# Post-norm transformer layer: grouped-query attention and ternary-weight gated feed-forward

A Trainium2 kernel in raw Bass, and a series of changes to it. Each change is traced through the code, then its result is given.

The kernel takes 16 batch entries (chunks) through attention, a layer norm, a ternary-weight gated feed-forward and a second layer norm, with each stage at a fixed slot offset and eight slots per chunk. Every engine runs the same slot sequence: slots 0 to 63 unrolled, four loop iterations of 16 slots, then the remaining slots unrolled. PE does the products and transposes into PSUM, Activation and the vector engine evacuate and normalise them, pool does small elementwise work, and SP moves data between HBM and SBUF. Counted semaphores order all cross-engine accesses, with `Step.count` giving the value to await for a chunk. Three short PSUM banks are shared by many stages through `BANK_TABLE`, and `use_short` waits for the release of a bank's previous user.

## The inputs

The reference program's inputs, by name, type and shape:

~~~text
L0_attn_x: float32 [16, 256, 256]
L0_attn_Wqkv: float32 [256, 384]
L0_attn_bqkv: float32 [384]
L0_attn_Wout: float32 [256, 256]
L0_attn_bout: float32 [256]
L0_ffn_w_gate_up: float32 [2048, 256]
L0_ffn_w_proj: float32 [256, 1024]
~~~

## The kernel

This version passes the check below. Parts that the changes do not touch are left out, as marked.

~~~python
from contextlib import ExitStack
import concourse.bass as bass
from concourse import mybir
ALU = mybir.AluOpType
ACT = mybir.ActivationFunctionType
AX = mybir.AxisListType
F32 = mybir.dt.float32
F32R = mybir.dt.float32r
BF16 = mybir.dt.bfloat16
P = 128
B, S, D = 16, 256, 256
H, G, HD = 16, 4, 16
KV = G * HD
F = 4 * D
TT = S // P
DT = D // P
FT = F // P
Q_GROUP = 64
BLOCK = 32
LN_EPS = 1e-5
RMS_EPS = 2.0 ** -23
SLOTS = 8
LOAD_X = 0
X_T = 1
PROJ_Q = 2
PROJ_K = 4
SAVE_Q = 2
STACK_QK = 3
STACK_REST = 8
MAX0 = 9
PROJ_V = 7
SHIFT_T = (13, 17)
EXP0 = 15
PV0 = 16
PV_NORM = (20, 24)
LOAD_RES = 22
ADD_BOUT = 24
PROJ_O = 26
LN1_APPLY = 28
X1_T = 29
FFN0 = 31
DOWN0 = 33
Y_COPY = 40
TWO_BANKS = SLOTS * (B - 1) + EXP0 + SLOTS
SUM_SQ = 40
LN2_STATS = 42
LN2_APPLY = 48
STORE = 50
X_HIGH = 1
Q_COPY = 2
Q_LOW = 2
V_COPY = 7
SHIFT_SPLIT = (13, 17)
O_ADD = 26
RSTD1 = 27
X1_HIGH = 29
X1_LOW = 30
GATE0 = 31
H0 = 31
H_HIGH0 = 32
H_LOW0 = 32
MEAN_SQ = 40
INV = 40
RSTD2 = 44
SHORT_ORDER = ("max0", "q", "max1", "sq", "k", "shift0", "o", "shift1", "v", "x", "x1")
SHORT_OFFSET = {"v": PROJ_V, "x": X_T, "q": PROJ_Q, "shift0": SHIFT_T[0], "shift1": SHIFT_T[1],
                "o": PROJ_O, "k": PROJ_K, "x1": X1_T, "sq": SUM_SQ}
SHORT_USES = [(m, name) for m in range(SLOTS) for name in SHORT_ORDER
              if name not in SHORT_OFFSET or SHORT_OFFSET[name] % SLOTS == m]
BANK_TABLE = {0: {"max0": 2, "max1": 1, "sq": 0},
              1: {"max0": 0, "max1": 2, "x": 0, "shift1": 1},
              2: {"max0": 2, "max1": 0, "q": 1, "o": 2},
              3: {"max0": 2, "max1": 1},
              4: {"max0": 0, "max1": 2, "k": 1},
              5: {"max0": 2, "max1": 1, "shift0": 0, "x1": 2},
              6: {"max0": 0, "max1": 1},
              7: {"max0": 0, "max1": 1, "v": 0}}
BANK = {(m, name): BANK_TABLE[m][name] for m, name in SHORT_USES}
W_READ = (1, 2, 3, 5, 8, 10, 12, 14, 16, 18, 20, 22)
W_MAKE = 1
W_TURN = (5, 8, 9, 10, 12, 14, 16, 18, 20, 22, 24, 26)
W_LATER = 9
CLOCK_FROM, CLOCK_TO = 2, 30
W_POOL_FROM = 4
LAST = SLOTS * B + STORE
LATE = SLOTS * (B + 1)
LOOP_FROM, BODY = 64, 2 * SLOTS
LOOPS = (SLOTS * B - LOOP_FROM) // BODY
def first_head(c):
    return 8 * (c // 4) + c % 4
def quadrant(g, i):
    return 2 * (g % 2) + i
class Step:
    def __init__(self, b, s, it):
        self.b, self.s, self.it = b, s, it
        self.par = b % 2
    def count(self, per, extra):
        v = per * self.b + extra
        assert self.it is None or v > 0
        return v if self.it is None else self.it * (2 * per) + v
    def count2(self, per, extra):
        v = per * (self.b // 2) + extra
        assert self.it is None or v > 0
        return v if self.it is None else self.it * per + v
    def seq(self):
        return self.b if self.it is None else self.it * 2 + self.b
class Slot:
    def __init__(self, t, it=None):
        self.t, self.it = t, it
    def once(self, offset):
        if (self.t - offset) % SLOTS:
            return None
        return self.chunk(offset)
    def chunk(self, offset):
        b, s = divmod(self.t - offset, SLOTS)
        if self.it is None and not 0 <= b < B:
            return None
        return Step(b, s, self.it)
def wait(eng, sem, value):
    if isinstance(value, int):
        if value > 0:
            eng.wait_ge(sem, value)
    else:
        eng.wait_ge(sem, value)
def run_slots(eng, slot):
    for t in range(LOOP_FROM):
        slot(Slot(t))
    with eng.Fori(0, LOOPS) as it:
        for t in range(BODY):
            slot(Slot(LOOP_FROM + t, it))
    for t in range(LOOP_FROM + BODY * LOOPS, LAST):
        slot(Slot(t))
def keys(n):
    if n.it is None and n.t == PROJ_Q:
        return Step(0, 0, None)
    st = n.once(PROJ_K)
    return st if st and (st.it is not None or st.b) else None
def late(n):
    return n.it is None and n.t >= LATE
def sums_on_dve(st):
    return st.it is None and st.b == B - 1
def previous_use(slot, position, uses):
    for back in range(slot.t + 1):
        earlier = Slot(slot.t - back, slot.it)
        for use in sorted(uses, key=lambda u: -u[1]):
            st = earlier.once(use[0])
            if st and (back or use[1] < position):
                return st, use
    return None
def postln_layer(nc, x, Wqkv, bqkv, Wout, bout, w_gate_up, w_proj, out):
    ctx = ExitStack()
    with ctx:
        def sb(name, shape, dt=F32):
            return ctx.enter_context(nc.sbuf_tensor(name, shape, dt))
        def ps(name, shape, dt=F32):
            return ctx.enter_context(nc.psum_tensor(name, shape, dt))
        def sem(name):
            return ctx.enter_context(nc.semaphore(name))
        NGU = 2 * F // P
        wgu_raw = sb("wgu_raw", [P, NGU, D])
        wp_raw = sb("wp_raw", [P, DT, F])
        PW = 2 * D
        PG = PW // Q_GROUP
# ... lines 164 to 171 left out
        wpT = sb("wpT", [P, FT, D], F32R)
        wqkv = sb("wqkv", [P, DT, D + 2 * KV])
        wo = sb("wo", [P, DT, D])
        bq = sb("bq", [P, DT])
        bq_s = sb("bq_s", [P, DT])
        bkv = sb("bkv", [2 * KV, 1])
        bo = sb("bo", [P, D])
        ident = sb("ident", [P, P])
        ident_bf = sb("ident_bf", [P, P], BF16)
        ones = sb("ones", [P, 1])
# ... lines 182 to 190 left out
        q_dram = nc.dram_tensor("q_dram", [2, 2, D, S], F32)
        k_dram = nc.dram_tensor("k_dram", [2, 2, KV, S], F32)
        SROWS = 4 * HD
        PAD = SROWS + 1
        XROWS = PAD + 2
# ... lines 196 to 201 left out
        NB = S // BLOCK
# ... lines 203 to 233 left out
        def short(n, name):
            if name == "k" and n.it is None and n.t == PROJ_Q:
                return short_ps[BANK[X_T, "x"]]
            return short_ps[BANK[SHORT_OFFSET.get(name, n.t) % SLOTS, name]]
# ... lines 238 to 259 left out
        exp_scored, exp_done = sem("exp_scored"), sem("exp_done")
        pv_done, pv_turned = sem("pv_done"), sem("pv_turned")
        den_done, att_done, att_turned = sem("den_done"), sem("att_done"), sem("att_turned")
        bout_added, o_made = sem("bout_added"), sem("o_made")
        r1_done, bn1_done, var1_done, ve1_done, rstd1_done, x1_done = (
            sem("r1_done"), sem("bn1_done"), sem("var1_done"), sem("ve1_done"), sem("rstd1_done"), sem("x1_done"))
# ... lines 266 to 281 left out
        for k in range(0, FT, 2):
            pieces.append((wp_raw[:, :, k * P:(k + 2) * P],
                           w_proj.rearrange("(t p) d -> p t d", p=P)[:, :, k * P:(k + 2) * P], [r * 2 * P + a * P for a in range(2) for r in range(DT)],
                           wpT[:, k:k + 2, :]))
        turn_banks = (ffn_ps, down_ps)
        def alternate(n, st):
            return n.it is None and n.t >= TWO_BANKS and st.s % 2 == 1
        def gate_up_bank(n, st, half):
            return exp_ps[:, half, 0:S] if alternate(n, st) else ffn_ps[:, half, :]
        def piece(n, later):
            return W_READ.index(n.t - later) if n.it is None and n.t - later in W_READ else None
        def turned_piece(n, later):
            return W_TURN.index(n.t - later) if n.it is None and n.t - later in W_TURN else None
        def w_dve_count(c):
            return 3 * min(c, W_POOL_FROM) + max(c - W_POOL_FROM, 0)
        def w_pool_count(c):
            return 2 * min(c, W_POOL_FROM) + 4 * max(c - W_POOL_FROM, 0)
        block = ctx.enter_context(nc.Block())
        @block.sync
        def _(sp):
            sp.dma_start(xn[:, 0], x[0].rearrange("(t p) d -> p t d", p=P)).then_inc(x_loaded[0], 16)
            sp.dma_start(xn[:, 1], x[1].rearrange("(t p) d -> p t d", p=P)).then_inc(x_loaded[1], 16)
            for c in range(W_LATER):
                sp.dma_start(pieces[c][0], pieces[c][1]).then_inc(w_loaded[c], 16)
            def sp_wait(semaphore, value):
                wait(sp, semaphore, value)
                if not isinstance(value, int):
                    sp.sem_inc(sp_waited, 1)
            def stack_queries(st, half):
                for c in range(4):
                    sp.dma_start(
                        q_st[c * HD:(c + 1) * HD, st.par, half * H // 2:(half + 1) * H // 2].bitcast(F32),
                        q_dram[st.par, c // 2, half * D // 2:(half + 1) * D // 2].rearrange("(h d) t -> d h t", d=HD)
                    ).then_inc(q_stacked[half][st.par], 16)
            def stack_keys(st):
                sp_wait(k_saved[st.par], st.count2(16, 16))
                for c in range(4):
                    sp.dma_start(
                        k_st[c * HD:(c + 1) * HD, st.par].bitcast(F32),
                        k_dram[st.par, c % 2].rearrange("(g d) t -> d g t", d=HD)).then_inc(k_stacked[st.par], 16)
            def slot(n):
                if st := keys(n):
                    sp_wait(k_lo, st.count(1, 1))
                    sp_wait(k_stacked[st.par], st.count2(64, 0))
                    sp.dma_start(k_dram[st.par].rearrange("a p t -> p a t"), k_p[:].bitcast(F32)
                                 ).then_inc(k_saved[st.par], 16)
                if st := n.once(LOAD_RES):
                    sp_wait(r1_done, st.count(1, -1))
                    sp.dma_start(res[:, st.par], x[st.seq()].rearrange("(t p) d -> p t d", p=P)
                                 ).then_inc(res_loaded[st.par], 16)
                if st := n.once(STACK_QK):
                    sp_wait(q_saved[st.par], st.count2(16, 16))
                    sp_wait(exp_scored, st.count(8, -12))
                    if st.it is None and st.b == 0:
                        stack_keys(st)
                    stack_queries(st, 0)
                    if st.it is None and st.b == 0:
                        stack_queries(st, 1)
                if n.it is None and n.t == STACK_QK + 1:
                    for g in range(G):
                        for i in range(2):
                            at, row = BLOCK * quadrant(g, i) + HD * (g // 2), HD * (g + 4 * i)
                            sp.dma_start(wo[at:at + HD], Wout.rearrange("(h r) n -> r h n", h=2)[row:row + HD]
                                         ).then_inc(wo_loaded, 16)
                    sp.dma_start(bo[:], bout.partition_broadcast(P)).then_inc(wo_loaded, 16)
                    for c in range(W_LATER, len(pieces)):
                        sp.dma_start(pieces[c][0], pieces[c][1]).then_inc(w_loaded[c], 16)
                if st := n.once(SAVE_Q):
                    sp_wait(q_lo, st.count(1, 1))
                    sp_wait(q_stacked[0][st.par], st.count2(64, 0))
                    sp_wait(q_stacked[1][st.par], st.count2(64, 0))
                    sp.dma_start(q_dram[st.par].rearrange("a (m p) t -> p a m t", p=P), q_p[:].bitcast(F32)
                                 ).then_inc(q_saved[st.par], 16)
                if (st := n.once(LOAD_X)) and not (st.it is None and st.b < 2):
                    sp_wait(xT_made, st.count(1, -1))
                    sp.dma_start(xn[:, st.par], x[st.seq()].rearrange("(t p) d -> p t d", p=P)
                                 ).then_inc(x_loaded[st.par], 16)
                if st := n.once(STORE):
                    sp_wait(y_done, st.count(TT, TT))
                    sp.dma_start(out[st.seq()].rearrange("(t p) d -> p t d", p=P), y_out[st.par]
                                 ).then_inc(stored[st.par], 16)
                if (st := n.once(STACK_REST)) and not (st.it is None and st.b == 0):
                    sp_wait(exp_scored, st.count(8, -8))
                    stack_keys(st)
                    stack_queries(st, 1)
                for half in range(2):
                    if st := n.once(SHIFT_T[half]):
                        sp_wait(shift_split, st.count(2, half + 1))
                        for part in range(2):
                            sp.dma_start(
                                q_st[PAD + part:PAD + part + 1, st.par, half * H // 2:(half + 1) * H // 2, :]
                                .bitcast(F32), shift_p[half][part][:].bitcast(F32)).then_inc(shift_loaded[half], 16)
# ... lines 374 to 377 left out
        def _(pe):
            def products(dst, lhs, rhs, start=True, stop=True):
                pairs = list(zip(lhs, rhs))
                for i, (a, b) in enumerate(pairs):
                    last = pe.matmul(dst, a, b, start=start and i == 0, stop=stop and i == len(pairs) - 1)
                return last
            pe.wait_ge(consts_made, 3)
            def turn_weights(c):
                pe.wait_ge(w_pool, w_pool_count(c + 1))
                if c >= 2:
                    pe.wait_ge(w_ev, c - 1)
                flat = w_hat[:, c % 4].rearrange("p g e -> p (g e)")
                for i, at in enumerate(pieces[c][2]):
                    last = pe.transpose(turn_banks[c % 2][:].rearrange("p a b -> p (a b)").bitcast(BF16)[:, i * P:(i + 1) * P],
                                        flat[:, at:at + P], ident_bf[:])
                last.then_inc(w_tr, 1)
# ... lines 394 to 405 left out
            def use_short(n, name):
                if found := previous_use(n, SHORT_ORDER.index(name), short_users[BANK[n.t % SLOTS, name]]):
                    st, (_, _, released, per, extra) = found
                    wait(pe, released, st.count(per, extra))
                return short(n, name)
            def max_scores(n, st, i):
                if i == 0 and st.s == 0:
                    wait(pe, k_stacked[st.par], st.count2(64, 64))
                if i == 0 and st.s % 4 == 0:
                    wait(pe, q_stacked[st.s // 4][st.par], st.count2(64, 64))
                bank = use_short(n, f"max{i}")
                head = first_head(st.s) + 4 * i
                for t in range(TT):
                    last = pe.matmul(bank[:, t * S:(t + 1) * S], q_st[0:PAD, st.par, head, t * P:(t + 1) * P],
                                     k_st[0:PAD, st.par, st.s % 4, :], start=True, stop=True)
                last.then_inc(max_scored, 1)
            def exp_scores(st):
                wait(pe, shift_loaded[st.s // 4], st.count(32, 32))
                wait(pe, exp_done, st.count(8, st.s))
                for t in range(TT):
                    last = pe.matmul(exp_ps[:, t, :], k_st[:, st.par, st.s % 4, t * P:(t + 1) * P],
                                     q_st[:, st.par, first_head(st.s):first_head(st.s) + 5:4, :], start=True, stop=True)
                last.then_inc(exp_scored, 1)
            def gate_up(n, st):
                wait(pe, x1T_hi, st.count(1, 1))
                if st.it is None and st.b == 0 and st.s == 0:
                    pe.wait_ge(w_ev, len(pieces))
                if alternate(n, st) and n.t - SLOTS < TWO_BANKS and st.s == 1:
                    wait(pe, exp_done, SLOTS * B)
# ... lines 435 to 446 left out
            def down(st):
                wait(pe, h_lo, st.count(8, st.s + 1))
                wait(pe, h_hi, st.count(8, st.s + 1))
                if st.s == 0:
                    wait(pe, y_copied, st.count(1, 0))
                for t in range(TT):
                    for a in range(2):
                        last = pe.matmul(down_ps[:, t, :], h_p[a][:, st.s % 4, t * P:(t + 1) * P], wpT[:, st.s, :],
                                         start=(st.s == 0 and t == 0 and a == 0), stop=(st.s == FT - 1 and a == 1),
                                         skip_group_check=True)
                last.then_inc(down_done, 1)
            def times_v(st):
# ... lines 459 to 461 left out
                for first in (st.s - 3, st.s - 1):
                    for t in range(TT):
                        for s in (first, first + 1):
                            for i in range(2):
                                r = 32 * quadrant(s % 4, i)
                                last = pe.matmul(pv_ps[r:r + 32, s % 4 // 2, :], v_ones[:, st.par, t, s % 4, :],
                                                 probs[:, s, t, i, :], start=(t == 0), stop=(t == TT - 1),
                                                 tile_position=(0, r))
                last.then_inc(pv_done, 1)
            def turn(bank, src, done):
                for i, blk in enumerate(src):
                    last = pe.transpose(bank[:, i * P:(i + 1) * P], blk, ident[:])
                last.then_inc(done, 1)
            def turn_maxima(bank, st, half):
                wait(pe, max_taken, st.count(16, 8 * half + 8))
                pe.transpose(bank[0:H * TT // 2, 0:P], row_max[:, st.par, half * H:(half + 1) * H], ident[:]
                             ).then_inc(shift_turned, 1)
            def keep_clock(n, count):
                if n.it is not None or not CLOCK_FROM <= n.t < CLOCK_TO:
                    return
                turned = sum(at < n.t for at in W_TURN)
                if turned:
                    pe.wait_ge(w_ev, turned - 1)
                for _ in range(count):
                    pe.matmul(turn_banks[turned % 2][:, 0, 0:P], ident[:], ident[:], start=True, stop=True)
            def slot(n):
# ... lines 488 to 510 left out
                if st := n.once(SUM_SQ):
                    bank = use_short(n, "sq")
                    wait(pe, h_summed, st.count(FT - 1, FT - 1))
                    for t in range(TT):
                        last = pe.matmul(bank[:, t:t + 1], sq_sum[:, st.par, t * P:(t + 1) * P], ones[:],
                                         start=True, stop=True)
                    last.then_inc(sq_summed, 1)
                if st := keys(n):
                    bank = use_short(n, "k") if n.t > PROJ_Q else short(n, "k")
                    last = products(bank[:, 0:S], [wqkv[:, k, D:] for k in range(DT)],
                                    [xT[:, k, :] for k in range(DT)])
                    last.then_inc(k_made, 1)
                if st := n.once(SHIFT_T[0]):
                    bank = use_short(n, "shift0")
                    turn_maxima(bank, st, 0)
                if st := n.once(PROJ_O):
                    bank = use_short(n, "o")
                    wait(pe, att_turned, st.count(2, 2))
                    if st.it is None and st.b == 0:
                        pe.wait_ge(wo_loaded, 16 * (2 * G + 1))
                    for t in range(TT):
                        last = products(bank[:, t * D:(t + 1) * D], [attT[:, m, t * P:(t + 1) * P] for m in range(DT)],
                                        [wo[:, m, :] for m in range(DT)])
                    last.then_inc(o_made, 1)
                if st := n.once(SHIFT_T[1]):
                    bank = use_short(n, "shift1")
                    turn_maxima(bank, st, 1)
                keep_clock(n, 2)
                if st := n.once(PROJ_V):
                    bank = use_short(n, "v")
                    wait(pe, k_copied, st.count(1, 1))
                    turn(bank, [kv_f[:, t * P:(t + 1) * P] for t in range(TT)], v_made)
                keep_clock(n, 2)
                if st := n.chunk(DOWN0):
                    down(st)
                if st := n.once(X_T):
                    bank = use_short(n, "x")
                    wait(pe, x_loaded[st.par], st.count2(16, 16))
                    turn(bank, [xn[:, st.par, t, k * P:(k + 1) * P] for k in range(DT) for t in range(TT)], xT_made)
                if (c := turned_piece(n, 0)) is not None:
                    turn_weights(c)
                if st := n.once(X1_T):
                    bank = use_short(n, "x1")
                    wait(pe, x1_done, st.count(TT, TT))
                    turn(bank, [x1[:, st.par, t, k * P:(k + 1) * P] for k in range(DT) for t in range(TT)], x1_turned)
            run_slots(pe, slot)
        @block.scalar
        def _(act):
            act.dma_start(wqkv[:], Wqkv.rearrange("(t p) n -> p t n", p=P)).then_inc(wqkv_loaded, 16)
            with nc.allow_non_contiguous_dma("bias columns"):
                act.dma_start(bq[:], bqkv[0:D].rearrange("(t p) -> p t", p=P)).then_inc(bias_loaded, 16)
                act.dma_start(bkv[:], bqkv[D:].rearrange("(p o) -> p o", o=1)).then_inc(bias_loaded, 16)
            def read_weights(c):
                raw = pieces[c][0]
                act.wait_ge(w_loaded[c], 16)
                if c >= 2:
                    act.wait_ge(w_pool, w_pool_count(c - 1))
                flat = w_bf[:, c % 2].rearrange("p g e -> p (g e)")
                act.activation(flat.rearrange("p (a b) -> p a b", a=2), raw, ACT.Identity).then_inc(w_act, 1)
                act.wait_ge(w_act, 3 * c + 1)
                act.activation(w_abs[:, c % 2].rearrange("p g e -> p (g e)"), flat, ACT.Abs).then_inc(w_act, 1)
                act.activation(w_sign[:, c % 2].rearrange("p g e -> p (g e)"), flat, ACT.Sign).then_inc(w_act, 1)
            def high(dst, src):
                return act.activation(dst, src, ACT.Identity)
            def both(n, name):
                return short(n, name)[:].rearrange("p (k t) -> p k t", k=2)
            def slot(n):
# ... lines 578 to 582 left out
                if st := n.once(LN2_APPLY):
                    wait(act, shift2_done, st.count(1, 1))
                    wait(act, stored[st.par], st.count2(16, 0))
                    for t in range(TT):
                        act.activation(y_out[st.par][:, t, :], r2[:, t, :], ACT.Identity, bias=shift2[:, t:t + 1],
                                       scale=rstd2[:, t:t + 1]).then_inc(y_done, 1)
                if (c := turned_piece(n, 1)) is not None:
                    act.wait_ge(w_tr, c + 1)
                    high(pieces[c][3], turn_banks[c % 2][:].rearrange("p a b -> p (a b)").bitcast(BF16)[:, 0:4 * P]
                         .rearrange("p (k t) -> p k t", k=2)).then_inc(w_ev, 1)
                if st := n.chunk(EXP0):
                    wait(act, exp_scored, st.count(8, st.s + 1))
                    wait(act, pv_done, st.count(2, st.s // 4 - 1))
                    act.activation(probs[:, st.s], exp_ps[:], ACT.Exp).then_inc(exp_done, 1)
                if st := n.once(X_HIGH):
# ... lines 598 to 600 left out
                if st := n.once(Q_COPY):
                    if st.it is None and st.b == 0:
                        act.wait_ge(bias_loaded, 16 * 2)
                        act.activation(bq_s[:], bq[:], ACT.Identity, scale=1.0 / HD).then_inc(bq_scaled, 1)
                        act.wait_ge(bq_scaled, 1)
                    wait(act, q_made, st.count(1, 1))
# ... lines 607 to 615 left out
                if st := keys(n):
                    wait(act, k_made, st.count(1, 1))
                    wait(act, k_lo, st.count(1, 0))
                    wait(act, v_made, st.count(1, 0))
                    if st.it is not None or st.b > 0:
                        wait(act, k_saved[1 - st.par], Step(st.b - 1, 0, st.it).count2(16, 16))
                    act.activation(kv_f[:], short(n, "k")[:, 0:S], ACT.Identity, bias=bkv[:, 0:1])
                    act.activation(k_p[:, 0, :], short(n, "k")[0:KV, 0:S], ACT.Identity, bias=bkv[0:KV, 0:1]
                                   ).then_inc(k_copied, 1)
                if st := n.chunk(H_HIGH0):
                    wait(act, h_done, st.count(8, st.s + 1))
# ... lines 627 to 637 left out
                if st := n.once(X1_HIGH):
                    wait(act, x1_turned, st.count(1, 1))
                    wait(act, ffn_made, st.count(8, -8))
                    high(x1T[0][:, st.par], both(n, "x1")).then_inc(x1T_hi, 1)
                if st := n.once(Y_COPY):
                    wait(act, down_done, st.count(8, 8))
                    wait(act, r2_done, st.count(TT, 0))
                    act.activation(y_sb[:], down_ps[:], ACT.Identity).then_inc(y_copied, 1)
                if st := n.once(LN1_APPLY):
                    wait(act, shift1_done, st.count(1, 1))
                    wait(act, r2_done, st.count(TT, -TT))
                    for t in range(TT):
                        act.activation(x1[:, st.par, t, :], r1[:, t, :], ACT.Identity, bias=shift1[:, t:t + 1],
                                       scale=rstd1[:, t:t + 1]).then_inc(x1_done, 1)
            run_slots(act, slot)
        @block.vector
        def _(dve):
            dve.memset(k_st[SROWS:XROWS].bitcast(F32), 1.0).then_inc(k_ones, 1)
            dve.memset(q_st[SROWS:PAD, 0].bitcast(F32), 0.0).then_inc(q_zeros[0], 1)
            def low(dst, src, hi):
                return dve.tensor_tensor(dst, src, hi.bitcast(F32), ALU.subtract)
            def both(n, name):
                return short(n, name)[:].rearrange("p (k t) -> p k t", k=2)
            def take_maximum(n, st, i):
                wait(dve, max_scored, st.count(16, 2 * st.s + i + 1))
                if st.s == 0 and i == 0:
                    wait(dve, shift_turned, st.count(2, -2))
                head = first_head(st.s) + 4 * i
                dve.tensor_reduce(row_max[:, st.par, head * TT:(head + 1) * TT], short(n, f"max{i}")[:].rearrange("p (t k) -> p t k", t=TT), AX.X, ALU.max
                                  ).then_inc(max_taken, 1)
            def shift_rows(n, st, half):
                src = short(n, f"shift{half}")[0:H * TT // 2, 0:P]
                hi, lo = shift_p[half]
                wait(dve, shift_turned, st.count(2, half + 1))
                wait(dve, shift_loaded[half], st.count(32, 0))
                dve.tensor_scalar(hi[:], src, -1.0, None, ALU.mult).then_inc(shift_hi, 1)
                wait(dve, shift_hi, st.count(2, half + 1))
                dve.scalar_tensor_tensor(lo[:], src, -1.0, hi[:].bitcast(F32), ALU.mult, ALU.subtract
                                         ).then_inc(shift_split, 1)
            def x1_low(n, st):
                wait(dve, x1T_hi, st.count(1, 1))
                low(x1T[1][:, st.par], both(n, "x1"), x1T[0][:, st.par]).then_inc(x1T_lo, 1)
            def tern_weights(c):
                dve.wait_ge(w_act, 3 * c + 3)
                dve.tensor_reduce(w_sum[:], w_abs[:, c % 2], AX.X, ALU.add).then_inc(w_red, 1)
                dve.wait_ge(w_red, 3 * c + 1)
                dve.tensor_scalar(w_scale[:, c % 2], w_sum[:], 1.0 / Q_GROUP, 1e-8, ALU.mult, ALU.max).then_inc(w_red, 1)
                dve.wait_ge(w_red, 3 * c + 2)
                dve.tensor_scalar(w_half[:], w_scale[:, c % 2], 0.5, None, ALU.mult).then_inc(w_red, 1)
                dve.wait_ge(w_red, 3 * c + 3)
                if c >= 4:
                    dve.wait_ge(w_tr, c - 3)
                half = w_half[:].unsqueeze(2).broadcast_to([P, PG, Q_GROUP])
                scale = w_scale[:, c % 2].unsqueeze(2).broadcast_to([P, PG, Q_GROUP])
                hat = w_hat[:, c % 4]
                dve.tensor_tensor(hat, w_abs[:, c % 2], half, ALU.is_gt).then_inc(w_dve, 1)
                if c < W_POOL_FROM:
                    dve.wait_ge(w_dve, 3 * c + 1)
                    dve.tensor_tensor(hat, hat, scale, ALU.mult).then_inc(w_dve, 1)
                    dve.wait_ge(w_dve, 3 * c + 2)
                    dve.tensor_tensor(hat, hat, w_sign[:, c % 2], ALU.mult).then_inc(w_dve, 1)
            def slot(n):
                if st := n.chunk(MAX0):
                    take_maximum(n, st, 0)
                if st := n.once(LN2_STATS):
# ... lines 703 to 705 left out
                    for t in range(TT):
                        dve.scalar_tensor_tensor(r2[:, t, :], y_sb[:, t, :], inv[:, t:t + 1], x1[:, st.par, t, :],
                                                 ALU.mult, ALU.add).then_inc(r2_done, 1)
                    for t in range(TT):
                        wait(dve, r2_done, st.count(TT, t + 1))
# ... lines 711 to 717 left out
                if st := n.chunk(GATE0):
                    wait(dve, tanh_done, st.count(8, st.s + 1))
                    dve.scalar_tensor_tensor(gated[:, st.s % 2, :], tanh[:, st.s % 2, :], 1.0, gate_up_bank(n, st, 1),
                                             ALU.add, ALU.mult).then_inc(gated_done, 1)
                if st := n.chunk(H0):
                    wait(dve, gated_done, st.count(8, st.s + 1))
                    wait(dve, h_lo, st.count(8, st.s - 1))
                    wait(dve, h_squared, st.count(8, st.s - 1))
                    dve.tensor_tensor(h_f[:, st.s % 2, :], gated[:, st.s % 2, :], gate_up_bank(n, st, 0), ALU.mult
                                      ).then_inc(h_done, 1)
                if st := n.once(SHIFT_SPLIT[0]):
                    shift_rows(n, st, 0)
                if (st := n.chunk(H_LOW0)) and st.s and sums_on_dve(st):
                    wait(dve, h_squared, st.count(8, st.s + 1))
                    wait(dve, h_summed, st.count(FT - 1, st.s - 1))
                    dve.tensor_tensor(sq_sum[:, st.par, :], sq_sum[:, st.par, :], h_sq[:, st.s % 2, :], ALU.add
                                      ).then_inc(h_summed, 1)
                if (st := n.once(X1_LOW)) and not late(n):
                    x1_low(n, st)
                if st := n.chunk(MAX0):
                    take_maximum(n, st, 1)
                if (c := piece(n, W_MAKE)) is not None:
                    tern_weights(c)
                if st := n.once(SHIFT_SPLIT[1]):
                    shift_rows(n, st, 1)
                if st := n.once(MEAN_SQ):
                    wait(dve, sq_summed, st.count(1, 1))
                    dve.tensor_scalar(ms[:], short(n, "sq")[:, 0:TT], 1.0 / F, 4.0 * RMS_EPS, ALU.mult, ALU.add
                                      ).then_inc(ms_done, 1)
                for half in range(2):
                    if st := n.once(PV_NORM[half]):
                        wait(dve, pv_done, st.count(2, half + 1))
                        wait(dve, att_done, st.count(2, half))
                        dve.transpose(pvT[:], pv_ps[:].rearrange("p g t -> p (g t)")).then_inc(pv_turned, 1)
                        wait(dve, pv_turned, st.count(2, half + 1))
                        dve.reciprocal(den_r[:], pvT[:].rearrange("p (n e) -> p n e", e=BLOCK)[:, :, HD]
                                       ).then_inc(den_done, 1)
                        wait(dve, den_done, st.count(2, half + 1))
                        wait(dve, att_turned, st.count(2, half))
                        dve.tensor_tensor(
                            attB[:].rearrange("p (b g d) -> p g b d", b=NB, g=2),
                            pvT[:].rearrange("p (g b e) -> p g b e", g=2, b=NB)[:, :, :, 0:HD],
                            den_r[:].rearrange("p (g b) -> p g b", g=2).unsqueeze(3).broadcast_to([P, 2, NB, HD]),
                            ALU.mult).then_inc(att_done, 1)
                        wait(dve, att_done, st.count(2, half + 1))
                        wait(dve, o_made, st.count(1, 0))
                        dve.transpose(attT[:, half, :], attB[:]).then_inc(att_turned, 1)
                if st := keys(n):
                    wait(dve, k_copied, st.count(1, 1))
                    low(k_p[:, 1, :], kv_f[0:KV, :], k_p[:, 0, :]).then_inc(k_lo, 1)
                if st := n.once(V_COPY):
                    wait(dve, v_made, st.count(1, 1))
                    wait(dve, pv_done, st.count(2, -2))
                    v = short(n, "v")[:, 0:TT * P].rearrange("p (t r g d) -> p t r g d", t=TT, r=2, g=G)
                    for t in range(TT):
                        last = dve.tensor_copy(v_ones[:, st.par, t, :, 0:HD], v[:, t, 1])
                    last.then_inc(v_copied, 1)
                if st := n.once(O_ADD):
                    wait(dve, o_made, st.count(1, 1))
                    wait(dve, bout_added, st.count(1, 1))
                    wait(dve, x1_done, st.count(TT, 0))
                    dve.tensor_tensor(r1[:], both(n, "o"), res[:, st.par], ALU.add).then_inc(r1_done, 1)
                    wait(dve, r1_done, st.count(1, 1))
# ... lines 781 to 788 left out
        def _(pool):
            pool.memset(ident[:], 0.0).then_inc(consts_made, 1)
            pool.memset(ones[:], 1.0)
            pool.memset(minus_half[:], -0.5)
            pool.memset(minus_one[:], -1.0)
            pool.memset(ln_eps[:], LN_EPS)
            pool.memset(v_ones[:], 1.0)
            pool.wait_ge(consts_made, 1)
            pool.affine_select(out=ident[:], in_=ident[:], compare_op=ALU.not_equal, fill=1.0, base=0,
                               pattern=[[-1, P]], channel_multiplier=1).then_inc(consts_made, 1)
            pool.wait_ge(consts_made, 2)
            pool.tensor_copy(ident_bf[:], ident[:]).then_inc(consts_made, 1)
            pool.wait_ge(consts_made, 3)
            pool.memset(q_st[SROWS:PAD, 1].bitcast(F32), 0.0).then_inc(q_zeros[1], 1)
            pool.wait_ge(q_zeros[1], 1)
            def rsqrt(dst, src, done):
                pool.tensor_tensor(dst, src, minus_half[:], ALU.pow).then_inc(done, 1)
            def slot(n):
                if st := n.chunk(H_LOW0):
                    wait(pool, h_hi, st.count(8, st.s + 1))
                    wait(pool, down_done, st.count(8, st.s - 3))
                    pool.tensor_tensor(h_p[1][:, st.s % 4, :], h_f[:, st.s % 2, :],
                                       h_p[0][:, st.s % 4, :].bitcast(F32), ALU.subtract).then_inc(h_lo, 1)
                    if st.s and not sums_on_dve(st):
                        wait(pool, h_squared, st.count(8, st.s + 1))
                        wait(pool, h_summed, st.count(FT - 1, st.s - 1))
                        pool.tensor_tensor(sq_sum[:, st.par, :], sq_sum[:, st.par, :], h_sq[:, st.s % 2, :], ALU.add
                                           ).then_inc(h_summed, 1)
                if st := n.once(RSTD1):
                    wait(pool, var1_done, st.count(TT, TT))
                    pool.tensor_tensor(ve1[:], mv1[:, :, 1], ln_eps[:], ALU.add).then_inc(ve1_done, 1)
                    wait(pool, ve1_done, st.count(1, 1))
                    rsqrt(rstd1[:], ve1[:], rstd1_done)
                    wait(pool, rstd1_done, st.count(1, 1))
                    pool.tensor_tensor(mean1[:], mv1[:, :, 0], minus_one[:], ALU.mult).then_inc(mean1_done, 1)
                    wait(pool, mean1_done, st.count(1, 1))
                    pool.tensor_tensor(shift1[:], mean1[:], rstd1[:], ALU.mult).then_inc(shift1_done, 1)
                if st := n.once(INV):
                    wait(pool, ms_done, st.count(1, 1))
                    rsqrt(inv[:], ms[:], inv_done)
                if st := n.once(Q_LOW):
                    wait(pool, q_copied, st.count(1, 1))
                    pool.tensor_tensor(q_p[:, 1], q_f[:], q_p[:, 0].bitcast(F32), ALU.subtract).then_inc(q_lo, 1)
                if (c := piece(n, W_MAKE)) is not None:
                    pool.wait_ge(w_dve, w_dve_count(c + 1))
                    hat = w_hat[:, c % 4]
                    if c >= W_POOL_FROM:
                        scale = w_scale[:, c % 2].unsqueeze(2).broadcast_to([P, PG, Q_GROUP])
                        pool.tensor_tensor(hat, hat, scale, ALU.mult).then_inc(w_pool, 1)
                        pool.wait_ge(w_pool, w_pool_count(c) + 1)
                        pool.tensor_tensor(hat, hat, w_sign[:, c % 2], ALU.mult).then_inc(w_pool, 1)
                        pool.wait_ge(w_pool, w_pool_count(c) + 2)
                    pool.tensor_tensor(hat, hat, w_bf[:, c % 2], ALU.subtract).then_inc(w_pool, 1)
                    pool.wait_ge(w_pool, w_pool_count(c + 1) - 1)
                    pool.tensor_tensor(hat, hat, w_bf[:, c % 2], ALU.add).then_inc(w_pool, 1)
                if st := n.once(RSTD2):
                    wait(pool, var2_done, st.count(TT, TT))
                    pool.tensor_tensor(ve2[:], mv2[:, :, 1], ln_eps[:], ALU.add).then_inc(ve2_done, 1)
                    wait(pool, ve2_done, st.count(1, 1))
                    rsqrt(rstd2[:], ve2[:], rstd2_done)
                    wait(pool, rstd2_done, st.count(1, 1))
                    pool.tensor_tensor(mean2[:], mv2[:, :, 0], minus_one[:], ALU.mult).then_inc(mean2_done, 1)
                    wait(pool, mean2_done, st.count(1, 1))
                    pool.tensor_tensor(shift2[:], mean2[:], rstd2[:], ALU.mult).then_inc(shift2_done, 1)
                if st := n.once(ADD_BOUT):
                    if st.it is None and st.b == 0:
                        pool.wait_ge(wo_loaded, 16 * (2 * G + 1))
                    wait(pool, res_loaded[st.par], st.count2(16, 16))
                    for t in range(TT):
                        last = pool.tensor_tensor(res[:, st.par, t, :], res[:, st.par, t, :], bo[:], ALU.add)
                    last.then_inc(bout_added, 1)
            run_slots(pool, slot)
_INS = ["L0_attn_x", "L0_attn_Wqkv", "L0_attn_bqkv", "L0_attn_Wout", "L0_attn_bout", "L0_ffn_w_gate_up",
        "L0_ffn_w_proj"]
def kernel(**inputs):
# ... lines 864 to 869 left out
    for name in _INS:
        a = _np.ascontiguousarray(inputs[name])
        arrays[f"in_{name}_dram"] = a
        args.append(nc.dram_tensor(f"in_{name}_dram", a.shape, _mybir.dt.from_np(a.dtype), kind="ExternalInput").ap())
    out = nc.dram_tensor("out_0_dram", (B, S, D), _mybir.dt.float32, kind="ExternalOutput").ap()
# ... lines 875 to 878 left out
~~~

## The check

Each version is built for the chip and then run in the instruction-level simulator with its race detector on. The run must end, and the outputs must be finite and agree with the reference within bounds. A version can fail by a data race (a PSUM bank conflict among them), a semaphore race, a deadlock, NaN or inf, wrong values, a read of memory that it has not written, or a refusal by the build. The simulator fills memory that was never written with NaN and refuses most reads of bytes that still belong to an earlier tile.

## Change 1, to the kernel above

This one passes the check and is taken as given; a later change starts from it.

~~~diff
--- before.py
+++ after.py
@@ -296,6 +296,12 @@
             return 3 * min(c, W_POOL_FROM) + max(c - W_POOL_FROM, 0)
         def w_pool_count(c):
             return 2 * min(c, W_POOL_FROM) + 4 * max(c - W_POOL_FROM, 0)
+        def normalised(eng):
+            return eng.tensor_tensor(
+                attB[:].rearrange("p (b g d) -> p g b d", b=NB, g=2),
+                pvT[:].rearrange("p (g b e) -> p g b e", g=2, b=NB)[:, :, :, 0:HD],
+                den_r[:].rearrange("p (g b) -> p g b", g=2).unsqueeze(3).broadcast_to([P, 2, NB, HD]),
+                ALU.mult).then_inc(att_done, 1)
         block = ctx.enter_context(nc.Block())
         @block.sync
         def _(sp):
~~~

## Change 2, to the kernel above

~~~diff
--- before.py
+++ after.py
@@ -746,7 +746,7 @@
                                       ).then_inc(ms_done, 1)
                 for half in range(2):
                     if st := n.once(PV_NORM[half]):
-                        wait(dve, pv_done, st.count(2, half + 1))
+                        wait(dve, pv_done, st.count(4, 2 * half + 2))
                         wait(dve, att_done, st.count(2, half))
                         dve.transpose(pvT[:], pv_ps[:].rearrange("p g t -> p (g t)")).then_inc(pv_turned, 1)
                         wait(dve, pv_turned, st.count(2, half + 1))
~~~

The change makes the vector engine's wait before it transposes `pv_ps` ask `pv_done` for `st.count(4, 2 * half + 2)` in place of `st.count(2, half + 1)`. Two things are to be checked: whether the calls of `times_v` raise `pv_done` to each value now awaited before PE itself depends on that transpose, and whether the loop form of the count advances as `pv_done` does per iteration.

`times_v` covers four steps per call, `st.s - 3` to `st.s`, and ends in one `last.then_inc(pv_done, 1)`, so a chunk's eight steps raise `pv_done` twice. With `PV0 = 16`, chunk 0 gets these increments in slots 19 and 23. In slot 20, `PV_NORM[0]`, the vector engine now asks for 4 * 0 + 2 = 2.

Its queue is strict FIFO, as the Trainium skill states in "PSUM — Partial Sum Buffer". Chunk 2's `k_lo`, the third, which SP awaits, and `take_maximum` of slot 21 stand behind that wait. `BANK_TABLE` puts `max1` of slots 21 and 22 (rows 5 and 6) both in bank 1. `use_short` holds the second until the first is released, and its reader is the blocked `take_maximum`. PE cannot leave slot 22, so the `times_v` of slot 23 is not issued and `pv_done` stays at 1. The circle is closed.

The rate is a second fault: `count` adds 8 per loop iteration against four increments. It is met later, because the loop starts at slot 64.

Verdict: it deadlocks.

Result: the version deadlocked.

~~~text
DeadlockException: Deadlock detected!
simulate(): machine quiescent with 24 timeline(s) still parked — deadlock:
  core 0 I-130: parked on SemWait { wait: SyncWait { sync_type: semaphore, id: 138, ant_name: Some("k_lo"), wait_mode: sem_ge_imm, wait_value: Some(3), wait_reg: None }, receive_overhead_ns: 0 }
  core 0 I-4078: parked on SemWait { wait: SyncWait { sync_type: semaphore, id: 158, ant_name: Some("exp_scored"), wait_mode: sem_ge_imm, wait_value: Some(8), wait_reg: None }, receive_overhead_ns: 8 }
  core 0 I-4080: parked on DeviceAcquire { device: Engine { engine: Activation, component: WAIT_STAGE }, role: OTHER, parts: DeviceParts { mask: 65535, mode: 0 } }
[cut]
~~~

## Change 3, on top of change 1

~~~diff
--- before.py
+++ after.py
@@ -33,6 +33,7 @@
 EXP0 = 15
 PV0 = 16
 PV_NORM = (20, 24)
+PV_BACK = (21, 25)
 LOAD_RES = 22
 ADD_BOUT = 24
 PROJ_O = 26
@@ -81,6 +82,7 @@
 W_TURN = (5, 8, 9, 10, 12, 14, 16, 18, 20, 22, 24, 26)
 W_LATER = 9
 CLOCK_FROM, CLOCK_TO = 2, 30
+CLOCK_WAIT, CLOCK_LONG = 8, 18
 W_POOL_FROM = 4
 LAST = SLOTS * B + STORE
 LATE = SLOTS * (B + 1)
@@ -139,6 +141,10 @@
     return n.it is None and n.t >= LATE
 def sums_on_dve(st):
     return st.it is None and st.b == B - 1
+def product_on_pool(st):
+    return st.it is not None or 2 <= st.b < B - 1
+def low_keys_on_pool(st):
+    return st.it is not None or st.b >= 3
 def previous_use(slot, position, uses):
     for back in range(slot.t + 1):
         earlier = Slot(slot.t - back, slot.it)
@@ -683,6 +689,10 @@
             def x1_low(n, st):
                 wait(dve, x1T_hi, st.count(1, 1))
                 low(x1T[1][:, st.par], both(n, "x1"), x1T[0][:, st.par]).then_inc(x1T_lo, 1)
+            def turn_attention(st, half):
+                wait(dve, att_done, st.count(2, half + 1))
+                wait(dve, o_made, st.count(1, 0))
+                dve.transpose(attT[:, half, :], attB[:]).then_inc(att_turned, 1)
             def tern_weights(c):
                 dve.wait_ge(w_act, 3 * c + 3)
                 dve.tensor_reduce(w_sum[:], w_abs[:, c % 2], AX.X, ALU.add).then_inc(w_red, 1)
@@ -758,17 +768,14 @@
                         wait(dve, pv_turned, st.count(2, half + 1))
                         dve.reciprocal(den_r[:], pvT[:].rearrange("p (n e) -> p n e", e=BLOCK)[:, :, HD]
                                        ).then_inc(den_done, 1)
-                        wait(dve, den_done, st.count(2, half + 1))
-                        wait(dve, att_turned, st.count(2, half))
-                        dve.tensor_tensor(
-                            attB[:].rearrange("p (b g d) -> p g b d", b=NB, g=2),
-                            pvT[:].rearrange("p (g b e) -> p g b e", g=2, b=NB)[:, :, :, 0:HD],
-                            den_r[:].rearrange("p (g b) -> p g b", g=2).unsqueeze(3).broadcast_to([P, 2, NB, HD]),
-                            ALU.mult).then_inc(att_done, 1)
-                        wait(dve, att_done, st.count(2, half + 1))
-                        wait(dve, o_made, st.count(1, 0))
-                        dve.transpose(attT[:, half, :], attB[:]).then_inc(att_turned, 1)
-                if st := keys(n):
+                        if not product_on_pool(st):
+                            wait(dve, den_done, st.count(2, half + 1))
+                            wait(dve, att_turned, st.count(2, half))
+                            normalised(dve)
+                            turn_attention(st, half)
+                    if (st := n.once(PV_BACK[half])) and product_on_pool(st):
+                        turn_attention(st, half)
+                if (st := keys(n)) and not low_keys_on_pool(st):
                     wait(dve, k_copied, st.count(1, 1))
                     low(k_p[:, 1, :], kv_f[0:KV, :], k_p[:, 0, :]).then_inc(k_lo, 1)
                 if st := n.once(V_COPY):
@@ -810,6 +817,11 @@
             def rsqrt(dst, src, done):
                 pool.tensor_tensor(dst, src, minus_half[:], ALU.pow).then_inc(done, 1)
             def slot(n):
+                for half in range(2):
+                    if (st := n.once(PV_BACK[half])) and product_on_pool(st):
+                        wait(pool, den_done, st.count(2, half + 1))
+                        wait(pool, att_turned, st.count(2, half))
+                        normalised(pool)
                 if st := n.chunk(H_LOW0):
                     wait(pool, h_hi, st.count(8, st.s + 1))
                     wait(pool, down_done, st.count(8, st.s - 3))
@@ -835,6 +847,10 @@
                 if st := n.once(Q_LOW):
                     wait(pool, q_copied, st.count(1, 1))
                     pool.tensor_tensor(q_p[:, 1], q_f[:], q_p[:, 0].bitcast(F32), ALU.subtract).then_inc(q_lo, 1)
+                if (st := keys(n)) and low_keys_on_pool(st):
+                    wait(pool, k_copied, st.count(1, 1))
+                    pool.tensor_tensor(k_p[:, 1, :], kv_f[0:KV, :], k_p[:, 0, :].bitcast(F32), ALU.subtract
+                                       ).then_inc(k_lo, 1)
                 if (c := piece(n, W_MAKE)) is not None:
                     pool.wait_ge(w_dve, w_dve_count(c + 1))
                     hat = w_hat[:, c % 4]
~~~

The change moves the `attB` product and the low half of `k_p` to the pool engine for most chunks, with the `attB` transpose one slot later at `PV_BACK`. Two things are to be checked: whether `den_done`, `att_done` and `att_turned` order every access to `pvT`, `den_r` and `attB` across both engines without a cycle, and whether `k_copied` and `k_lo` still guard `kv_f` and `k_p`.

In `PV_NORM` the vector engine writes `pvT`, then `den_r`, and raises `den_done`. For chunk 2, half 0, in slot 36, that makes 5. In slot 37 pool waits for `den_done` 5 and `att_turned` 4, so its inputs are complete and the old `attB` has been transposed; `normalised(pool)` raises `att_done` to 5. `turn_attention` waits for that 5 and raises `att_turned` to 5. The next rewrite of `pvT`, in slot 40, waits for `att_done` 5, so pool's reads are over. Each half adds one to each semaphore on either engine. No cycle forms: the product stands first in pool's slot 37 and awaits vector work of slots 36 and 32.

Pool reads `kv_f` and `k_p[:, 0, :]` after `k_copied`, 4 for chunk 3. Activation rewrites them for chunk 4 only after `k_lo` 4, and SP stores `k_p` after the same 4. At the handover, Activation awaits the vector engine's `k_lo` 3 and chunk 2's `k_saved` before raising `k_copied` to 4, so pool's write of `k_p[:, 1, :]` follows both.

Verdict: it passes the check.

Result: the version passed the check.

## Change 4, on top of change 3

~~~diff
--- before.py
+++ after.py
@@ -561,6 +561,10 @@
                     turn(bank, [xn[:, st.par, t, k * P:(k + 1) * P] for k in range(DT) for t in range(TT)], xT_made)
                 if (c := turned_piece(n, 0)) is not None:
                     turn_weights(c)
+                if n.it is None and n.t == CLOCK_WAIT:
+                    pe.wait_ge(w_ev, 1)
+                    for _ in range(CLOCK_LONG):
+                        pe.matmul(turn_banks[0][:, 0, 0:P], ident[:], ident[:], start=True, stop=True)
                 if st := n.once(X1_T):
                     bank = use_short(n, "x1")
                     wait(pe, x1_done, st.count(TT, TT))
~~~

The change makes PE, in slot `CLOCK_WAIT`, wait for `w_ev` to reach 1 and then issue `CLOCK_LONG` extra matmuls of `ident` into `turn_banks[0]`. Two things are to be checked: whether `turn_banks[0]` holds no unread result from that wait until the next `turn_weights` writes it, and whether the scalar engine can raise `w_ev` to 1 without anything PE issues after the wait.

`turn_banks` is `(ffn_ps, down_ps)`. Piece 0 goes into `ffn_ps` in slot 5, and Activation's read of it in slot 6 raises `w_ev` to 1. In slot 8 `turn_weights(1)` fills `down_ps`, which the 18 matmuls do not touch. After the wait, `ffn_ps` therefore holds nothing unread. `turn_weights(2)` writes it in slot 9, and Activation returns to it in slot 10, after `w_tr` 3. The Trainium skill, "TensorE: Matmul & The Clock Gate", has matmuls complete in program order, so the extra ones are over before that read. By "PSUM — Partial Sum Buffer", two-byte transposes overwrite and never accumulate, so no product of `ident` remains in the piece.

Activation's increment awaits `w_tr` 1, raised by `turn_weights(0)` in slot 5. Its `Q_COPY` and first `keys` work wait for `q_made` and `k_made`, which belong to slot 2. PE has issued all of these before the wait in slot 8. `keep_clock` in slot 9 asks for the same value: `turned` is 2, and `turned - 1` is 1.

Verdict: it passes the check.

Result: the version passed the check.
